# A change to a kernel

A Trainium2 kernel in raw Bass. Each change is traced through the code before it is run; then its result is given, and at the end why.

## The inputs

From the reference program:

~~~python
kernel_name = 'mk_seq_preln_d1_jaxref_r8_34f60e'
_drawn_inputs = setup_inputs
def setup_inputs(seed: int=0):
    np.random.seed(seed)
    _w = jnp.asarray
    def _L0_attn_setup():
        import jax, jax.numpy as jnp
        import numpy as np
        EPS = 1e-05
        NUM_HEADS = 16
        FEATURE_DIM = 16
        CHUNK = 64
        def _phi(x):
            f = x.shape[-1]
            return (x[..., :, None] * x[..., None, :]).reshape(*x.shape[:-1], f * f)
        key = jax.random.key(seed)
        ks = jax.random.split(key, 5)
        b, l, d = (4, 256, 128)
        h, f = (NUM_HEADS, FEATURE_DIM)
        hd = d // h
        scale = 0.02
        return {'hidden_states': jax.random.normal(ks[0], (b, l, d), jnp.float32), 'Wq': jax.random.normal(ks[1], (d, h * f), jnp.float32) * scale, 'Wk': jax.random.normal(ks[2], (d, h * f), jnp.float32) * scale, 'Wv': jax.random.normal(ks[3], (d, h * hd), jnp.float32) * scale, 'Wo': jax.random.normal(ks[4], (h * hd, d), jnp.float32) * scale}
    _L0_attn_in = _L0_attn_setup()
    def _L0_ffn_setup():
        import jax, jax.numpy as jnp
        import numpy as np
        B, S, D, E, K = (4, 256, 128, 8, 2)
        H = 4 * D
        key = jax.random.key(seed)
        ks = jax.random.split(key, 4)
        sc = lambda n: 1.0 / np.sqrt(n)
        return {'x': jax.random.normal(ks[0], (B, S, D), jnp.float32), 'gate_w': jax.random.normal(ks[1], (D, E), jnp.float32) * sc(D), 'gate_b': jnp.zeros((E,), jnp.float32), 'w1': jax.random.normal(ks[2], (E, D, H), jnp.float32) * sc(D), 'b1': jnp.zeros((E, H), jnp.float32), 'w2': jax.random.normal(ks[3], (E, H, D), jnp.float32) * sc(H), 'b2': jnp.zeros((E, D), jnp.float32)}
    _L0_ffn_in = _L0_ffn_setup()
    _d = {'L0_attn_hidden_states': _L0_attn_in['hidden_states'], 'L0_attn_Wq': _L0_attn_in['Wq'], 'L0_attn_Wk': _L0_attn_in['Wk'], 'L0_attn_Wv': _L0_attn_in['Wv'], 'L0_attn_Wo': _L0_attn_in['Wo'], 'L0_ffn_gate_w': _L0_ffn_in['gate_w'], 'L0_ffn_gate_b': _L0_ffn_in['gate_b'], 'L0_ffn_w1': _L0_ffn_in['w1'], 'L0_ffn_b1': _L0_ffn_in['b1'], 'L0_ffn_w2': _L0_ffn_in['w2'], 'L0_ffn_b2': _L0_ffn_in['b2']}
    _x0 = _d['L0_attn_hidden_states']
    _d['L0_attn_hidden_states'] = jax.random.normal(jax.random.fold_in(jax.random.key(seed), 1), (16, 256, 128), dtype=_x0.dtype)
    del _x0
    return _d
def setup_inputs(seed=0):
    import zlib
    import numpy as np
    out = dict(_drawn_inputs(seed))
    spreads = {'L0_ffn_gate_b': (0.0, 0.1), 'L0_ffn_b1': (0.0, 0.1), 'L0_ffn_b2': (0.0, 0.1)}
    factors = {}
    for name, (base, spread) in spreads.items():
        noise = np.random.default_rng([zlib.crc32(name.encode()), seed]).standard_normal(out[name].shape)
        drawn = base * np.exp(spread * noise) if base else spread * noise
        out[name] = jnp.asarray(drawn.astype(out[name].dtype))
    for name, factor in factors.items():
        out[name] = (out[name] * factor).astype(out[name].dtype)
    return out
~~~

## The kernel

This version passes the check below. Parts that the changes do not touch are left out, as marked.

~~~python
import math
import numpy as np
import concourse.bass as bass
from concourse import mybir
from contextlib import ExitStack
def after(engine, semaphore, count):
    if not (isinstance(count, int) and count <= 0):
        engine.wait_ge(semaphore, count)
def attention_moe_kernel(nc, x, Wq, Wk, Wv, Wo, gate_w, gate_b, w1, b1, w2, b2, out):
    fp32 = mybir.dt.float32
    bf16 = mybir.dt.bfloat16
    i32 = mybir.dt.int32
# ... lines 13 to 15 left out
    NB, L, D = x.shape
    P = 128
    NTK = L // P
    H, F, HD = 16, 16, 8
    E, _, FF = w1.shape
    FC = FF // P
# ... lines 22 to 24 left out
    TINY = 1e-30
# ... lines 26 to 40 stand in the diff
    REGION = TOK + P
    PADDED = 3
    NOWHERE = TOK
    TILES = TOK // P + E - 1
    EARLY = NP - 2
# ... lines 46 to 49 left out
    WIDE = WORDS * PACK
# ... lines 51 to 54 left out
    with ctx:
        def sb(name, shape, dt=fp32):
            return ctx.enter_context(nc.sbuf_tensor(name, shape, dt))
        def sem(name):
# ... lines 59 to 65 stand in the diff
        gb_sb = sb("gb_sb", [P, E])
# ... lines 67 to 69 left out
        b1_sb = sb("b1_sb", [P, E * FC])
# ... lines 71 to 76 stand in the diff
        parity_i = sb("parity_i", [P, 1], i32)
        parity = sb("parity", [P, 2])
# ... lines 79 to 81 left out
        base = sb("base", [P, E])
# ... lines 83 to 85 left out
        tile_row = sb("tile_row", [1, WIDE])
        upto = sb("upto", [1, E, E])
        powers = sb("powers", [1, PACK])
        rows = sb("rows", [P, NB, NTK, ROWW])
# ... lines 90 to 92 left out
        rstd1 = sb("rstd1", [P, NB, NTK])
        std1 = sb("std1", [P, NB, NTK])
# ... lines 95 to 103 stand in the diff
        o_sb = sb("o_sb", [P, L // STRIP, NG, 2, HD])
        oT = sb("oT", [P, L])
# ... lines 106 to 108 left out
        raw_x = sb("raw_x", [P, NB, NTK, E])
        raw = sb("raw", [P, NB, NTK, E])
# ... lines 111 to 117 left out
        score = sb("score", [P, PT, E])
# ... lines 119 to 141 left out
        hT = [sb(f"hT{i}", [P, FF]) for i in range(HT)]
# ... lines 143 to 153 stand in the diff
        wk_in = sem("wk_in")
        wq_in = sem("wq_in")
        wo_in = sem("wo_in")
        wv_in = sem("wv_in")
        gate_in = sem("gate_in")
        bias_in = sem("bias_in")
# ... lines 160 to 162 left out
        pool_step = sem("pool_step")
        dve_const = sem("dve_const")
        gate_step = sem("gate_step")
        gate_made = sem("gate_made")
# ... lines 167 to 179 left out
        half_k_ready = [sem(f"half_k_ready{r}") for r in range(2)]
        q_ready = sem("q_ready")
        k_ready = [sem(f"k_ready{r}") for r in range(2)]
        v_done = sem("v_done")
        v_ready = sem("v_ready")
        raw_ready = sem("raw_ready")
        scored = sem("scored")
        squared = sem("squared")
        masked = sem("masked")
        av_done = sem("av_done")
        u_ready = sem("u_ready")
# ... lines 191 to 193 left out
        x2_ready = sem("x2_ready")
# ... lines 195 to 204 left out
        counts_read = sem("counts_read")
# ... lines 206 to 222 left out
        y_begun = sem("y_begun")
# ... lines 224 to 230 stand in the diff
        def pair_of(p, lag):
            return (p - lag) // PAIR if 0 <= p - lag < NB and (p - lag) % PAIR == 0 else None
        def ln1_count(b):
            return b + 1 if b < PAIR else b // PAIR + PAIR
        def of_pair(t, k):
# ... lines 236 to 241 stand in the diff
                skip_runtime_bounds_check_because="the table's entries are clamped to that range")[1]
# ... lines 243 to 251 left out
        def _(sp):
            def load_x(b):
                sp.dma_start(rows[:, b, :, 0:D], x[b].rearrange("(j p) d -> p j d", p=P)).then_inc(x_in[b], 16)
            load_x(0)
            sp.dma_start(gw_sb[:, :], gate_w).then_inc(gate_in, 16)
# ... lines 257 to 268 stand in the diff
            for b in range(6, NB):
# ... lines 270 to 272 left out
            sp.dma_start(b1_rows[:, :], b1.rearrange("e (c f) -> (e c) f", f=P)).then_inc(moe_w, 16)
            sp.dma_start(b2_sb[:, :], b2.rearrange("e n -> (e n)").partition_broadcast(P)).then_inc(moe_w, 16)
            sp.wait_ge(pool_const, 1)
# ... lines 276 to 318 left out
            for t in range(TILES - Y, TILES):
                written(sp, t)
        @block.scalar
# ... lines 322 to 333 stand in the diff
                nc.scalar.activation(expo[:, :, :], shifted[:, :, :], ACT.Exp).then_inc(expo_ready, 1)
            def copy_xnT(b):
                act.wait_ge(tn_done, b + 1)
                after(act, v_done, b - 1)
# ... lines 338 to 360 stand in the diff
            act.wait_ge(dve_const, 2)
            half_keys(0, half_k, half_k_ready[0])
            def first_period():
# ... lines 364 to 368 left out
                act.wait_ge(dve_const, 5)
                place_v(0)
# ... lines 371 to 400 stand in the diff
                act.wait_ge(xwt_done, t + 1)
                after(act, up_done, t - XWT + 1)
                nc.scalar.copy(xwT[t % XWT][:, :], xw_bank[:, 0:P]).then_inc(xwT_ready, 1)
# ... lines 404 to 435 left out
        def _(pool):
# ... lines 437 to 442 stand in the diff
            nc.gpsimd.iota(parity_i[:, :], pattern=[[0, 1]], base=0, channel_multiplier=1).then_inc(pool_step, 1)
            pool.wait_ge(pool_step, 1)
            nc.gpsimd.affine_select(out=ident[:, :], in_=ident[:, :], compare_op=ALU.not_equal, fill=1.0,
# ... lines 446 to 451 stand in the diff
            nc.gpsimd.iota(tile_i[:, :], pattern=[[1, WIDE]], base=0, channel_multiplier=0).then_inc(pool_step, 1)
# ... lines 453 to 463 stand in the diff
                pool.wait_ge(ln1_var, n)
                nc.gpsimd.tensor_tensor(rstd1[:, at, :], ve1[:, at, :], minus_half[:, 0:at.stop - at.start, :],
                                        ALU.pow).then_inc(ln1_rstd, 1)
            def norm2_root(k):
                pool.wait_ge(ln2_stats, PAIR * k + PAIR)
                nc.gpsimd.tensor_scalar_add(of_pair(ve2, k), of_pair(rows, k)[:, :, :, FACTOR],
                                            LN_EPS).then_inc(ln2_var, 1)
                pool.wait_ge(ln2_var, k + 1)
                nc.gpsimd.tensor_tensor(of_pair(rstd2, k), of_pair(ve2, k), minus_half[:, :, :],
                                        ALU.pow).then_inc(ln2_rstd, 1)
            def scatter(b):
                pool.wait_ge(slots_ready, b // PAIR + 1)
# ... lines 476 to 479 left out
                for j in range(NTK):
                    nc.gpsimd.indirect_dma_start(
# ... lines 482 to 490 stand in the diff
            def send_result(t):
                pool.wait_ge(y_ready, t + 1)
                nc.gpsimd.indirect_dma_start(
                    out=out.rearrange("b l d -> (b l) d"),
                    out_offset=bass.IndirectOffsetOnAxis(ap=xr[t % XR][:, IDCOL:IDCOL + 1].bitcast(i32), axis=0),
                    in_=y_sb[t % Y][:, :], in_offset=None,
# ... lines 497 to 524 stand in the diff
# ... lines 525 to 530 left out
        def _(dve):
# ... lines 532 to 558 left out
            dve.wait_ge(pool_step, 2)
            nc.vector.tensor_scalar_add(centre[:, :], ident[:, :], -1.0 / D).then_inc(dve_const, 1)
# ... lines 561 to 586 stand in the diff
                dve.wait_ge(u_ready, b + 1)
                heads = u_sb[:, :, :, :, :].rearrange("p n g r w -> p (n g) r w")
                nc.vector.tensor_scalar_add(den[:, :, :], heads[:, :, :, HD], ATT_EPS).then_inc(den_step, 1)
# ... lines 590 to 592 left out
                nc.vector.tensor_tensor(o_sb[:, :, :, :, :].rearrange("p n g r d -> p (n g) r d"), heads[:, :, :, 0:HD],
                                        rden[:, :, :].unsqueeze(3).broadcast_to([P, NG * L // STRIP, 2, HD]),
                                        ALU.mult).then_inc(den_step, 1)
                dve.wait_ge(den_step, 3 * b + 3)
                after(dve, wo_done, b)
# ... lines 598 to 606 stand in the diff
                for j in range(NTK):
                    ins = nc.vector.bn_stats(stats2[:, b, j, :], rows[:, b, j, 0:D])
                ins.then_inc(ln2_step, 1)
# ... lines 610 to 612 left out
                ins.then_inc(ln2_stats, 1)
# ... lines 614 to 638 left out
            def route_best(k):
                def then(n, ins):
                    logits_then(k, n, ins)
                then(6, nc.vector.reduce_sum(rank[:, :, :], ahead[:, :, :, :], AX.X))
                then(7, nc.vector.scalar_tensor_tensor(out=best[:, :, :], in0=rank[:, :, :], scalar=1.5,
                                                       in1=shared(number1[:, :]), op0=ALU.is_lt, op1=ALU.mult))
# ... lines 645 to 676 left out
            def route_taken(k):
                def then(n, ins):
                    place_then(k, n, ins)
                then(2, nc.vector.tensor_tensor(picked[:, 1, :, :], onehot[:, PT:2 * PT, :], place[:, :, :], ALU.mult))
                then(3, nc.vector.reduce_sum(taken[:, :, :], picked[:, :, :, :], AX.X))
# ... lines 682 to 725 left out
            def tiles_before(parts):
                ntile, step, cum = parts[0:3]
                tabled(nc.vector.tensor_tensor(below[:, :, :], upto[:, :, :],
                                               ntile.unsqueeze(1).broadcast_to([1, E, E]), ALU.mult))
                tabled(nc.vector.reduce_sum(cum, below[:, :, :], AX.X))
            def tiles_passed(parts):
                step, cum, tile_e, skipped = parts[1], parts[2], parts[4], parts[5]
                tabled(nc.vector.tensor_tensor(passed[:, :, :], tile_no[:, :].unsqueeze(2).broadcast_to([1, WIDE, E]),
                                               over_tiles(cum), ALU.is_ge))
                nc.vector.reduce_sum(tile_e, passed[:, :, :], AX.X)
                tabled(nc.vector.tensor_tensor(skipped, passed[:, :, :], over_tiles(step), ALU.mult))
            def tiles_packed(parts):
                tile_e, skipped, skip, weighted = parts[4:8]
                nc.vector.reduce_sum(skip, skipped, AX.X)
                tabled(nc.vector.scalar_tensor_tensor(
                    out=weighted, in0=tile_e.rearrange("p (n k) -> p n k", n=WORDS), scalar=float(E - 1),
                    in1=powers[:, :].unsqueeze(1).broadcast_to([1, WORDS, PACK]), op0=ALU.min, op1=ALU.mult))
            def table_done(parts, w, at):
                skip, weighted, packed, t_row = parts[6:10]
                nc.vector.reduce_sum(packed, weighted, AX.X)
                tabled(nc.vector.tensor_tensor(t_row, skip, at[:, :], ALU.add))
                nc.vector.tensor_scalar(row_i[w][:, :], t_row, float(E * REGION), None, ALU.min)
                nc.vector.tensor_copy(expert_i[w][:, :], packed).then_inc(table_ready[w], 1)
            def first_left(parts):
# ... lines 750 to 759 left out
                nc.vector.tensor_tensor(tile_row_b[:, :], tile_row[:, :], first_b.broadcast_to([1, WIDE]),
# ... lines 761 to 773 stand in the diff
                    half_keys(0, half_k_ready[0], half_k_ready[1])
# ... lines 775 to 788 stand in the diff
                    nc.vector.tensor_scalar(upto[:, :, :], ties[0:1, :, :].rearrange("p a b -> p b a"), 0.0, None, ALU.is_gt)
# ... lines 790 to 806 stand in the diff
                    spread(late)
# ... lines 808 to 823 stand in the diff
            def relu_high(t, e):
                dve.wait_ge(up_done, t + 1)
                after(dve, down_done, t - HT + 1)
                for c in range(FC // 2, FC):
                    at = (c - FC // 2) * P
# ... lines 829 to 892 left out
        def _(pe):
            def mm(o, l, r, start=True, stop=True):
# ... lines 895 to 932 stand in the diff
# ... lines 933 to 935 left out
                for j in range(NTK):
                    last = transpose(p6[:, j * P:(j + 1) * P], xn[b % 2][:, j, :])
                last.then_inc(tn_done, 1)
            def project_q(b):
                pe.wait_ge(xnT_ready, b + 1)
                for g in range(NG):
                    last = mm(p6[:, g * L:(g + 1) * L], wq_sb[:, g * P:(g + 1) * P], xnT[b % 2][:, :])
# ... lines 943 to 975 stand in the diff
                last.then_inc(prefix_done, 1)
            def centre_gate():
# ... lines 978 to 989 stand in the diff
            pe.wait_ge(pool_step, 1)
            stay_busy(6, sc[:, 0, :])
            pe.wait_ge(dve_const, 2)
# ... lines 993 to 997 left out
            project_half(first_k[0], wk_sb, 0, half_k)
# ... lines 999 to 1051 stand in the diff
                transpose(xw_bank[:, 0:P], xw[t % 2][:, :]).then_inc(xwt_done, 1)
            def go_up(t):
# ... lines 1054 to 1060 stand in the diff
                    at = (c % (FC // 2)) * P
                    last = mm(up_bank[t % 2][c // (FC // 2)][:, at:at + P], w1_t[t % W1][:, c * P:(c + 1) * P],
                              xwT[t % XWT][:, :])
                last.then_inc(up_done, 1)
            def go_down(t, e):
# ... lines 1066 to 1068 left out
                if t == 0:
                    pe.wait_ge(u_ready, NB)
                if t == 1:
                    pe.wait_ge(k_ready[1], NB)
                for c in range(FC):
                    last = mm(down_bank[t % 2][:, 0:D], hT[t % HT][:, c * P:(c + 1) * P],
                              w2_sb[:, bass.ds(e * (FC * D) + c * D, D)], start=c == 0, stop=c == FC - 1)
                last.then_inc(down_done, 1)
# ... lines 1077 to 1088 stand in the diff
# ... lines 1089 to 1107 left out
def kernel(**inputs):
    import numpy as _np
    import concourse.bacc as _bacc
    from concourse import mybir as _mybir
# ... lines 1112 to 1119 stand in the diff
    args.append(nc.dram_tensor("out_0", shape, _mybir.dt.float32, kind="ExternalOutput").ap())
# ... lines 1121 to 1123 left out
~~~

## The check

Each version is built for the chip and then run in the instruction-level simulator with its race detector on. The run must end, and the outputs must be finite and agree with the reference within bounds. A version can fail by a data race, a semaphore race, a deadlock, NaN or inf, wrong values, a read of memory that it has not written, or a refusal by the build. The simulator fills memory that was never written with NaN and refuses most reads of bytes that still belong to an earlier tile. The race detector takes semaphore waits and drains, with what follows from them, as order. Queue order serves between TensorE's matmuls and transposes, except in the row-tile case below; on another engine it does not order a compute instruction's write after an earlier compute instruction's read, whatever the distance. It also counts as data races, when nothing orders them, two engines on one PSUM bank and 32-partition quadrant, reads included; two matmuls from different row tiles of one tiling mode into one bank and quadrant; and two Pool instructions in which different Q7 cores both read or both write the same 16 partitions, the cores being counted from each operand's start partition. A wait on an engine's compute instruction covers its earlier compute instructions. Most reads of SBUF or PSUM bytes last written under another tensor's name are refused, padding included.

## Change 1, to the kernel above

~~~diff
--- before.py
+++ after.py
@@ -26,15 +26,21 @@
     Q_SCALE = float(F) ** -0.5
     HG = P // F
     NG = H // HG
-    GROUPS = 4
-    GH = H // GROUPS
     STRIP = 32
     SUB = 16
-    SW = L + P
+    GH = P // STRIP
+    CH = P // 2
+    NK = L // CH
+    PLACE = [(c - 1) % NK for c in range(NK)]
+    MEETS = [(0, L), (0, L - CH), (CH, L - CH), (2 * CH, L - CH)]
+    UNITS = [[(0, 0), (0, 3), (0, 2)], [(0, 1), (1, 1)], [(1, 0), (1, 3), (1, 2)]]
+    NU = len(UNITS)
+    WIDTH = [sum(MEETS[c][1] - MEETS[c][0] for _, c in unit) for unit in UNITS]
     PAIR = 2
     NP = NB // PAIR
     PT = PAIR * NTK
     DE = D + E
+    VW = D // 2 + E
     ROWW = D + 3
     MEAN, FACTOR, IDCOL = D, D + 1, D + 2
     SHIFT = MEAN
@@ -59,7 +65,7 @@
             return ctx.enter_context(nc.semaphore(name))
         wq_sb = sb("wq_sb", [P, H * F])
         wk_sb = sb("wk_sb", [P, H * F])
-        wv_sb = sb("wv_sb", [P, DE])
+        wv_sb = sb("wv_sb", [P, 2, VW])
         wo_sb = sb("wo_sb", [P, DE])
         woT = sb("woT", [P, D])
         gw_sb = sb("gw_sb", [P, E])
@@ -71,6 +77,8 @@
         b2_sb = sb("b2_sb", [P, E * D])
         ident = sb("ident", [P, P])
         centre = sb("centre", [P, P])
+        triangle = sb("triangle", [P, P])
+        causal = sb("causal", [P, CH])
         before = sb("before", [P, P], bf16)
         ones = sb("ones", [P, P], bf16)
         minus_half = sb("minus_half", [P, PAIR, NTK])
@@ -95,9 +103,9 @@
         xn = [sb(f"xn{i}", [P, NTK, D]) for i in range(2)]
         xnT = [sb(f"xnT{i}", [P, L]) for i in range(2)]
         q_sb = [sb(f"q_sb{i}", [P, NG * L]) for i in range(2)]
-        k_sb = [[sb(f"k_sb{i}{r}", [P, NG * L]) for r in range(2)] for i in range(2)]
-        v_ext = [sb(f"v_ext{i}", [P, NTK, 2, H // 2, STRIP]) for i in range(2)]
-        scores = [sb(f"scores{g}", [P, GH, 3, P]) for g in range(GROUPS)]
+        k_sb = [sb(f"k_sb{i}", [P, NG, NK, 2, CH]) for i in range(2)]
+        v_ext = [sb(f"v_ext{i}", [P, NK, H // 2, STRIP]) for i in range(2)]
+        scores = [[sb(f"scores{u}{i}", [P, GH, WIDTH[u]]) for i in range(2 if u < 2 else 1)] for u in range(NU)]
         u_sb = sb("u_sb", [P, L // STRIP, NG, 2, SUB])
         den = sb("den", [P, NG * L // STRIP, 2])
         rden = sb("rden", [P, NG * L // STRIP, 2])
@@ -143,11 +151,15 @@
         y_sb = [sb(f"y_sb{i}", [P, D]) for i in range(Y)]
         sc = ctx.enter_context(nc.psum_tensor("sc", [P, GH, 512], fp32))
         av, p5, p6, p7 = [ctx.enter_context(nc.psum_tensor(n, [P, 512], fp32)) for n in ("av", "p5", "p6", "p7")]
-        projected = p7[:, 0:NTK * DE].rearrange("p (j d) -> p j d", j=NTK)
-        counted = p7[:, NTK * DE:NTK * DE + (PT + 1) * E]
+        values = p7[:, 0:NK * VW].rearrange("p (c d) -> p c d", c=NK)
+        counted = p7[:, NK * VW:NK * VW + (PT + 1) * E]
+        projected = [bank[:, 0:NTK * DE].rearrange("p (j d) -> p j d", j=NTK) for bank in (p5, p7)]
+        def output_bank(b):
+            return projected[0 if b < NB - 2 else 1]
         first_k = [p5[:, 0:L], av[:, 0:L]]
         first_q = [p6[:, 0:L], av[:, L:2 * L]]
         turned, centred, gated = p7[:, 0:D], p7[:, D:DE], p7[:, DE:DE + E]
+        gate_w_at = wv_sb[:, 0, D // 2:VW]
         up_bank = [[sc[:, 0, :], sc[:, 1, :]], [sc[:, 2, :], sc[:, 3, :]]]
         xw_bank = p6[:, :]
         down_bank = [av[:, :], p5[:, :]]
@@ -224,7 +236,7 @@
         y_ready = sem("y_ready")
         y_out = [sem(f"y_out{i}") for i in range(Y)]
         MOE_WEIGHTS = 3 * 16
-        CORE, LATE, TAIL, LOGITS, CHOICE, SEND = 1, 2, 3, 4, 5, 6
+        CORE, LATE, TAIL, LOGITS, CHOICE, SEND = 1, 2, 3, 4, 5, 5
         PERIODS = range(-1, NB + CORE)
         def of(p, lag):
             return p - lag if 0 <= p - lag < NB else None
@@ -236,6 +248,16 @@
             return t[:, PAIR * k:PAIR * k + PAIR]
         def flat(ap):
             return ap.rearrange("p b j -> p (b j)")
+        def unit(b, u):
+            return scores[u][b % len(scores[u])]
+        def diagonal(b, u):
+            if u == 1:
+                return unit(b, u)[:, :, :].rearrange("p c (n t) -> p c n t", n=2)[:, :, :, 0:CH]
+            return unit(b, u)[:, :, L - CH:L + 2 * CH].rearrange("p c (n t) -> p c n t", n=3)
+        def not_after(own):
+            return causal[:, :].unsqueeze(1).unsqueeze(1).broadcast_to(own.shape)
+        def by_chunk(ap):
+            return ap.rearrange("p (g n t) -> p g n t", n=NK, t=CH)
         def loaded(engine, table, most):
             return nc.values_load_multi_w_load_instructions(
                 table, engines=[engine.engine], min_val=0, max_val=most,
@@ -257,12 +279,8 @@
             sp.dma_start(wk_sb[:, :], Wk).then_inc(wk_in, 16)
             sp.dma_start(wq_sb[:, :], Wq).then_inc(wq_in, 16)
             load_x(1)
-            by_half = Wo.rearrange("(g c x) n -> g c x n", g=NG, x=2 * HD)
-            for c in range(GH):
-                for g in range(NG):
-                    at = STRIP * c + 2 * HD * g
-                    sp.dma_start(wo_sb[at:at + 2 * HD, 0:D], by_half[g, c]).then_inc(wo_in, 16)
-            sp.dma_start(wv_sb[:, 0:D], Wv).then_inc(wv_in, 16)
+            sp.dma_start(wo_sb[:, 0:D], Wo).then_inc(wo_in, 16)
+            sp.dma_start(wv_sb[:, :, 0:D // 2], Wv.rearrange("p (r w) -> p r w", r=2)).then_inc(wv_in, 16)
             for b in range(2, 6):
                 load_x(b)
             sp.dma_start(gb_sb[:, :], gate_b.partition_broadcast(P)).then_inc(bias_in, 16)
@@ -322,12 +340,12 @@
         def _(act):
             def copy_gate():
                 act.wait_ge(gate_step, 1)
-                nc.scalar.copy(wv_sb[:, D:DE], centred).then_inc(gate_made, 1)
-            def square(b, g):
-                act.wait_ge(scored, GROUPS * b + g + 1)
-                after(act, av_done, GROUPS * (b - 1) + g + 1)
-                nc.scalar.activation(scores[g][:, :, :, :].rearrange("p c a t -> p c (a t)"), sc[:, :, 0:SW],
-                                     ACT.Square, scale=Q_SCALE).then_inc(squared, 1)
+                nc.scalar.copy(wv_sb[:, :, D // 2:VW], centred.unsqueeze(1).broadcast_to([P, 2, E])).then_inc(gate_made, 1)
+            def square(b, u):
+                act.wait_ge(scored, NU * b + u + 1)
+                after(act, av_done, b - 1 if u < 2 else b)
+                nc.scalar.activation(unit(b, u)[:, :, :], sc[:, :, 0:WIDTH[u]], ACT.Square,
+                                     scale=Q_SCALE).then_inc(squared, 1)
             def exponent(k):
                 act.wait_ge(shifted_ready, k + 1)
                 after(act, onehot_ready, k)
@@ -338,23 +356,24 @@
                 nc.scalar.copy(xnT[b % 2][:, :], p6[:, 0:L]).then_inc(xnT_ready, 1)
             def copy_q(b):
                 act.wait_ge(q_done, b + 1)
-                after(act, scored, GROUPS * (b - 1))
+                after(act, scored, NU * (b - 1))
                 nc.scalar.copy(q_sb[b % 2][:, :], p6[:, :]).then_inc(q_ready, 1)
             def part_k(b):
                 act.wait_ge(k_done, b + 1)
-                after(act, scored, GROUPS * (b - 1))
-                nc.scalar.activation(k_sb[b % 2][0][:, :], p5[:, :], ACT.Copy, scale=parity[:, 0:1]).then_inc(k_ready[0], 1)
+                after(act, scored, NU * (b - 1))
+                nc.scalar.activation(k_sb[b % 2][:, :, :, 0, :], by_chunk(p5[:, :]), ACT.Copy,
+                                     scale=parity[:, 0:1]).then_inc(k_ready[0], 1)
             def place_v(b):
                 act.wait_ge(v_done, b + 1)
-                after(act, av_done, GROUPS * (b - 1))
+                after(act, av_done, b - 1)
                 for r in range(2):
-                    ins = nc.scalar.copy(
-                        v_ext[b % 2][:, :, r, :, SUB * r:SUB * r + HD],
-                        projected[:, :, 0:D].rearrange("p j (x r d) -> p j x r d", r=2, d=HD)[:, :, :, r, :])
+                    half = slice(CH * r, CH * (r + 1))
+                    ins = nc.scalar.copy(v_ext[b % 2][half, :, :, SUB * r:SUB * r + HD],
+                                         values[half, :, 0:D // 2].rearrange("p c (x d) -> p c x d", d=HD))
                 ins.then_inc(v_ready, 1)
             def half_keys(h, done, ready):
                 act.wait_ge(done, 1)
-                nc.scalar.activation(k_sb[0][0][:, h * L:(h + 1) * L], first_k[h], ACT.Copy,
+                nc.scalar.activation(k_sb[0][:, h:h + 1, :, 0, :], by_chunk(first_k[h]), ACT.Copy,
                                      scale=parity[:, 0:1]).then_inc(ready, 1)
             copy_gate()
             copy_xnT(0)
@@ -371,30 +390,28 @@
                 copy_q(1)
                 square(0, 2)
                 part_k(1)
+                copy_xnT(2)
                 place_v(1)
-                square(0, 3)
-                copy_xnT(2)
             for p in PERIODS:
                 new, core, nxt = of(p, 0), of(p, CORE), of(p, -1)
-                choice = pair_of(p, CHOICE)
+                logits = pair_of(p, LOGITS)
                 if core is None:
                     continue
                 if core == 0:
                     first_period()
                     continue
                 square(core, 0)
-                if choice is not None:
-                    exponent(choice)
                 if new is not None:
                     copy_q(new)
+                    part_k(new)
                 square(core, 1)
+                if logits is not None and p < NB:
+                    exponent(logits)
                 square(core, 2)
-                if new is not None:
-                    part_k(new)
-                    place_v(new)
-                square(core, 3)
                 if nxt is not None:
                     copy_xnT(nxt)
+                if new is not None:
+                    place_v(new)
                 if p == NB:
                     exponent(NP - 2)
             def copy_xwT(t):
@@ -437,6 +454,7 @@
             nc.gpsimd.memset(ident[:, :], 0.0)
             nc.gpsimd.memset(before[:, :], 1.0)
             nc.gpsimd.memset(ones[:, :], 1.0)
+            nc.gpsimd.memset(triangle[:, :], 1.0)
             nc.gpsimd.memset(minus_half[:, :, :], -0.5)
             nc.gpsimd.memset(ties[:, :, :], -TINY)
             nc.gpsimd.memset(base[:, :], -float(REGION))
@@ -446,6 +464,8 @@
                                     base=0, pattern=[[-1, P]], channel_multiplier=1).then_inc(pool_step, 1)
             nc.gpsimd.affine_select(out=before[:, :], in_=before[:, :], compare_op=ALU.is_gt, fill=0.0,
                                     base=0, pattern=[[1, P]], channel_multiplier=-1)
+            nc.gpsimd.affine_select(out=triangle[:, :], in_=triangle[:, :], compare_op=ALU.is_ge, fill=0.0,
+                                    base=0, pattern=[[1, P]], channel_multiplier=-1)
             nc.gpsimd.affine_select(out=ties[:, :, :], in_=ties[:, :, :], compare_op=ALU.is_gt, fill=TINY,
                                     base=0, pattern=[[1, E], [-1, E]], channel_multiplier=0)
             nc.gpsimd.iota(number1_i[:, :], pattern=[[1, E]], base=1, channel_multiplier=0)
@@ -453,11 +473,12 @@
             pool.wait_ge(pool_step, 3)
             nc.gpsimd.tensor_copy(number1[:, :], number1_i[:, :])
             nc.gpsimd.tensor_copy(tile_no[:, :], tile_i[:, :])
-            def mask(b, g):
-                pool.wait_ge(squared, GROUPS * b + g + 1)
-                nc.gpsimd.affine_select(out=scores[g][:, :, 0:2, :], in_=scores[g][:, :, 0:2, :],
-                                        compare_op=ALU.is_ge, fill=0.0, base=0,
-                                        pattern=[[0, GH], [0, 2], [1, P]], channel_multiplier=-1).then_inc(masked, 1)
+            def mask(b, u):
+                pool.wait_ge(squared, NU * b + u + 1)
+                if b == 0 and u == 0:
+                    pool.wait_ge(dve_const, 3)
+                own = diagonal(b, u)
+                nc.gpsimd.tensor_tensor(own, own, not_after(own), ALU.mult).then_inc(masked, 1)
             def norm1_root(n, at):
                 pool.wait_ge(ln1_stats, n)
                 nc.gpsimd.tensor_scalar_add(ve1[:, at, :], mv1[:, at, :, 1], LN_EPS).then_inc(ln1_var, 1)
@@ -482,9 +503,13 @@
                         out=region, out_offset=bass.IndirectOffsetOnAxis(ap=slot_i[:, b, j:j + 1], axis=0),
                         in_=rows[:, b, j, :], in_offset=None).then_inc(rows_out[b // (PAIR * EARLY)], 16)
             nc.gpsimd.memset(pad_rows[:, :, :], 0.0)
-            nc.gpsimd.iota(rows[:, :, :, IDCOL].bitcast(i32), pattern=[[L, NB], [P, NTK]], base=0,
+            nc.gpsimd.iota(rows[:, :, 0, IDCOL].bitcast(i32), pattern=[[L, NB]], base=CH, channel_multiplier=1)
+            nc.gpsimd.iota(rows[0:CH, :, 1, IDCOL].bitcast(i32), pattern=[[L, NB]], base=L - CH,
                            channel_multiplier=1).then_inc(pool_step, 1)
             pool.wait_ge(pool_step, 4)
+            nc.gpsimd.iota(rows[CH:P, :, 1, IDCOL].bitcast(i32), pattern=[[L, NB]], base=0,
+                           channel_multiplier=1).then_inc(pool_step, 1)
+            pool.wait_ge(pool_step, 5)
             nc.gpsimd.memset(pad_rows[:, :, IDCOL].bitcast(i32), NOWHERE).then_inc(pool_const, 1)
             for b in range(PAIR):
                 norm1_root(b + 1, slice(b, b + 1))
@@ -497,28 +522,23 @@
                     bounds_check=TOK - 1, oob_is_err=False).then_inc(y_out[t % Y], 16)
             for p in PERIODS:
                 core, send, roots1, logits = of(p, CORE), of(p, SEND), pair_of(p, -3), pair_of(p, LOGITS)
+                if core is None:
+                    continue
                 if p == NB:
                     scatter(send)
-                if core is not None:
-                    mask(core, 0)
-                if p == NB:
-                    scatter(send + 1)
+                if logits is not None:
+                    norm2_root(logits)
+                if roots1 is not None and roots1 > 2:
+                    norm1_root(ln1_count(PAIR * roots1), slice(PAIR * roots1, PAIR * roots1 + PAIR))
+                mask(core, 0)
                 if p == 1:
                     norm1_root(ln1_count(PAIR), slice(PAIR, 2 * PAIR))
-                if roots1 is not None and roots1 > 2:
-                    norm1_root(ln1_count(PAIR * roots1), slice(PAIR * roots1, PAIR * roots1 + PAIR))
-                if core is not None:
-                    mask(core, 1)
-                if logits is not None:
-                    norm2_root(logits)
-                if core is not None:
-                    mask(core, 2)
+                mask(core, 1)
                 if roots1 == 2:
                     norm1_root(ln1_count(2 * PAIR), slice(2 * PAIR, 3 * PAIR))
                 if send is not None and p < NB:
                     scatter(send)
-                if core is not None:
-                    mask(core, 3)
+                mask(core, 2)
             norm2_root(NP - 1)
             scatter(NB - 4)
             scatter(NB - 3)
@@ -561,26 +581,33 @@
             norm1_stats((0,), 1)
             norm1_apply(0)
             norm1_stats((1,), 2)
-            nc.vector.memset(v_ext[0][:, :, :, :, :], 0.0)
+            nc.vector.memset(v_ext[0][:, :, :, :], 0.0)
+            dve.wait_ge(pool_step, 3)
+            for r in range(2):
+                half = slice(CH * r, CH * (r + 1))
+                nc.vector.tensor_copy(causal[half, :], triangle[half, half])
             nc.vector.memset(onehot[:, :, :], 0.0).then_inc(dve_const, 1)
             def part_k(b):
                 dve.wait_ge(k_ready[0], b + 1)
-                after(dve, scored, GROUPS * (b - 1))
-                nc.vector.tensor_scalar(k_sb[b % 2][1][:, :], p5[:, :], parity[:, 1:2], None, ALU.mult).then_inc(k_ready[1], 1)
+                after(dve, scored, NU * (b - 1))
+                nc.vector.tensor_scalar(k_sb[b % 2][:, :, :, 1, :], by_chunk(p5[:, :]), parity[:, 1:2], None,
+                                        ALU.mult).then_inc(k_ready[1], 1)
             def half_keys(h, taken, ready):
                 dve.wait_ge(taken, 1)
-                nc.vector.tensor_scalar(k_sb[0][1][:, h * L:(h + 1) * L], first_k[h], parity[:, 1:2], None,
+                nc.vector.tensor_scalar(k_sb[0][:, h:h + 1, :, 1, :], by_chunk(first_k[h]), parity[:, 1:2], None,
                                         ALU.mult).then_inc(ready, 1)
             def half_queries(h, done, ready):
                 dve.wait_ge(done, 1)
                 nc.vector.tensor_copy(q_sb[0][:, h * L:(h + 1) * L], first_q[h]).then_inc(ready, 1)
             def gate_x(b):
                 dve.wait_ge(v_ready, b + 1)
-                nc.vector.tensor_tensor(raw_x[:, b, :, :], projected[:, :, D:DE],
-                                        std1[:, b, :].unsqueeze(2).broadcast_to([P, NTK, E]),
-                                        ALU.mult).then_inc(raw_ready, 1)
+                for r in range(2):
+                    half = slice(CH * r, CH * (r + 1))
+                    ins = nc.vector.tensor_tensor(raw_x[half, b, :, :], values[half, r::2, D // 2:VW],
+                                                  std1[half, b, :].unsqueeze(2).broadcast_to([CH, NTK, E]), ALU.mult)
+                ins.then_inc(raw_ready, 1)
             def spread(b):
-                dve.wait_ge(av_done, GROUPS * (b + 1))
+                dve.wait_ge(av_done, b + 1)
                 nc.vector.transpose(u_sb[:, :, :, :, :].rearrange("p n g r w -> p g n (r w)"),
                                     av[:, :].rearrange("p (g n w) -> p g n w", g=NG, w=STRIP)).then_inc(u_ready, 1)
             def divide(b):
@@ -598,9 +625,9 @@
                 nc.vector.transpose(oT[:, :], o_sb[:, :, :, :, :].rearrange("p n g r d -> p (n g r d)")).then_inc(oT_ready, 1)
             def residual(b):
                 dve.wait_ge(wo_done, b + 1)
-                nc.vector.tensor_tensor(rows[:, b, :, 0:D], projected[:, :, 0:D], rows[:, b, :, 0:D], ALU.add)
+                nc.vector.tensor_tensor(rows[:, b, :, 0:D], output_bank(b)[:, :, 0:D], rows[:, b, :, 0:D], ALU.add)
                 dve.wait_ge(raw_ready, b + 1)
-                nc.vector.tensor_tensor(raw[:, b, :, :], projected[:, :, D:DE], raw_x[:, b, :, :],
+                nc.vector.tensor_tensor(raw[:, b, :, :], output_bank(b)[:, :, D:DE], raw_x[:, b, :, :],
                                         ALU.add).then_inc(x2_ready, 1)
             def norm2_stats(b):
                 dve.wait_ge(x2_ready, b + 1)
@@ -761,13 +788,7 @@
                                         ALU.add).then_inc(left_ready, 1)
             first, second = table_parts(p6), table_parts(p7)
             for p in PERIODS:
-                if p == NB:
-                    first_counts(first)
-                    tiles_before(first)
-                    tiles_passed(first)
-                    tiles_packed(first)
-                    table_done(first, 0, tile_row)
-                new, late, tail, nxt = of(p, 0), of(p, LATE), of(p, TAIL), of(p, -1)
+                new, core, late, tail, nxt = of(p, 0), of(p, CORE), of(p, LATE), of(p, TAIL), of(p, -1)
                 stats, logits, choice = pair_of(p, -4), pair_of(p, LOGITS), pair_of(p, CHOICE)
                 if p == 0:
                     half_queries(0, half_q, half_q_ready)
@@ -775,14 +796,14 @@
                     norm1_apply(1)
                     dve.wait_ge(gate_step, 2)
                     nc.vector.tensor_copy(woT[:, :], turned).then_inc(gate_made, 1)
-                    nc.vector.memset(v_ext[1][:, :, :, :, :], 0.0).then_inc(dve_const, 1)
+                    nc.vector.memset(v_ext[1][:, :, :, :], 0.0).then_inc(dve_const, 1)
                     dve.wait_ge(gate_step, 3)
                     nc.vector.tensor_copy(wo_sb[:, D:DE], gated).then_inc(gate_made, 1)
                     half_queries(1, q_done, q_ready)
                     dve.wait_ge(dve_const, 4)
                     for i in range(2):
                         for r in range(2):
-                            last = nc.vector.memset(v_ext[i][:, :, r, :, SUB * r + HD:SUB * r + HD + 1], 1.0)
+                            last = nc.vector.memset(v_ext[i][CH * r:CH * (r + 1), :, :, SUB * r + HD:SUB * r + HD + 1], 1.0)
                     last.then_inc(dve_const, 1)
                     half_keys(1, k_ready[0], k_ready[1])
                     dve.wait_ge(pool_step, 3)
@@ -790,17 +811,39 @@
                     nc.vector.tensor_scalar(tile_row[:, :], tile_i[:, :], float(P), None, ALU.mult)
                     norm1_stats((2, 3), ln1_count(2))
                     gate_x(0)
-                if stats is not None and p > 0:
-                    norm1_stats((PAIR * stats, PAIR * stats + 1), ln1_count(PAIR * stats))
                 if tail is not None:
                     residual(tail)
+                if core is not None and core > 0:
+                    gate_x(core)
+                if tail is not None:
                     norm2_stats(tail)
+                if p == NB:
+                    first_counts(first)
+                    tiles_before(first)
+                    tiles_passed(first)
+                    tiles_packed(first)
+                    table_done(first, 0, tile_row)
                 if choice is not None:
                     route_sum(choice)
                     route_score(choice)
                     route_onehot(choice)
                 if nxt is not None and nxt > 1:
                     norm1_apply(nxt)
+                if logits == 0:
+                    dve.wait_ge(bias_in, 16)
+                if logits is not None and p < NB:
+                    route_logits(logits)
+                if new is not None and new > 0:
+                    part_k(new)
+                if choice is not None:
+                    route_place(choice)
+                    route_taken(choice)
+                    route_rows(choice)
+                if logits is not None and p < NB:
+                    route_ahead(logits)
+                    route_best(logits)
+                if stats is not None and p > 0:
+                    norm1_stats((PAIR * stats, PAIR * stats + 1), ln1_count(PAIR * stats))
                 if p == 1:
                     norm1_stats((4, 5), ln1_count(4))
                 if late is not None:
@@ -808,16 +851,6 @@
                     divide(late)
                 if p == NB:
                     first_left(first)
-                if new is not None and new > 0:
-                    part_k(new)
-                    gate_x(new)
-                if choice is not None:
-                    route_place(choice)
-                    route_taken(choice)
-                    route_rows(choice)
-                if logits is not None:
-                    if logits == 0:
-                        dve.wait_ge(bias_in, 16)
                     route_logits(logits)
                     route_ahead(logits)
                     route_best(logits)
@@ -895,38 +928,46 @@
                 return nc.tensor.matmul(o, lhsT=l, rhs=r, start=start, stop=stop)
             def transpose(o, i):
                 return nc.tensor.transpose(o, i, ident[:, :])
-            def score_group(b, g):
-                if b == 0 and g == 0:
+            def pieces(u):
+                at = 0
+                for g, c in UNITS[u]:
+                    lo, hi = MEETS[c]
+                    yield g, c, lo, hi, slice(at, at + hi - lo)
+                    at += hi - lo
+            def score(b, u):
+                if b == 0 and u == 0:
                     pe.wait_ge(half_q_ready, 1)
-                if b == 0 and g < 2:
-                    pe.wait_ge(half_k_ready[g], 1)
-                if g == (2 if b == 0 else 0):
+                    pe.wait_ge(half_k_ready[0], 1)
+                    pe.wait_ge(half_k_ready[1], 1)
+                if u == (1 if b == 0 else 0):
                     pe.wait_ge(q_ready, b + 1)
-                if b == 0 and g >= 2 or b > 0 and g < 2:
-                    pe.wait_ge(k_ready[g % 2], b + 1)
-                after(pe, squared, GROUPS * b + g)
-                q, k, at = q_sb[b % 2], k_sb[b % 2][g % 2], (g // 2) * L
-                for c in range(GH):
-                    strip = slice(STRIP * c, STRIP * (c + 1))
-                    mm(sc[:, c, P:SW], k[strip, at:at + P], q[strip, at:at + L])
-                for c in range(GH):
-                    strip = slice(STRIP * c, STRIP * (c + 1))
-                    last = mm(sc[:, c, 0:P], k[strip, at + P:at + L], q[strip, at + P:at + L])
+                    pe.wait_ge(k_ready[0], b + 1)
+                    pe.wait_ge(k_ready[1], b + 1)
+                after(pe, squared, NU * b + u)
+                for g, c, lo, hi, at in pieces(u):
+                    for n in range(GH):
+                        strip = slice(STRIP * n, STRIP * (n + 1))
+                        last = mm(sc[:, n, at], k_sb[b % 2][strip, g, PLACE[c], :, :].rearrange("p r t -> p (r t)"),
+                                  q_sb[b % 2][strip, g * L + lo:g * L + hi])
                 last.then_inc(scored, 1)
-            def weigh(b, g):
-                gg, r = g // 2, g % 2
-                pe.wait_ge(masked, GROUPS * b + g + 1)
-                if g == 0:
-                    pe.wait_ge(v_ready, b + 1)
-                    after(pe, u_ready, b)
-                v, half = v_ext[b % 2], gg * L
-                for c in range(GH):
-                    mm(av[STRIP * c:STRIP * (c + 1), half:half + L], v[:, 0, r, GH * gg + c, :],
-                       scores[g][:, c, 1:3, :], start=r == 0, stop=False)
-                for c in range(GH):
-                    last = mm(av[STRIP * c:STRIP * (c + 1), half + P:half + L], v[:, 1, r, GH * gg + c, :],
-                              scores[g][:, c, 0, :], start=False, stop=r == 1)
-                last.then_inc(av_done, 1)
+            def weigh(b):
+                pe.wait_ge(v_ready, b + 1)
+                after(pe, u_ready, b)
+                def weigh_piece(u, g, c, lo, hi, at):
+                    for n in range(GH):
+                        ins = mm(av[STRIP * n:STRIP * (n + 1), g * L + lo:g * L + hi],
+                                 v_ext[b % 2][:, PLACE[c], GH * g + n, :], unit(b, u)[:, n, at], start=c == 0, stop=c == 1)
+                    return ins
+                both = list(pieces(1))
+                pe.wait_ge(masked, 2 * (NU * b + 1))
+                for piece in pieces(0):
+                    weigh_piece(0, *piece)
+                pe.wait_ge(masked, 2 * (NU * b + 2))
+                weigh_piece(1, *both[0])
+                pe.wait_ge(masked, 2 * (NU * b + 3))
+                for piece in pieces(2):
+                    weigh_piece(2, *piece)
+                weigh_piece(1, *both[1]).then_inc(av_done, 1)
             def transpose_xn(b):
                 pe.wait_ge(xn_ready, b + 1)
                 if b == 1:
@@ -943,33 +984,41 @@
                 last.then_inc(q_done, 1)
             def project_k(b):
                 after(pe, k_ready[1], b)
+                after(pe, x2_ready, b - 2)
                 for g in range(NG):
                     last = mm(p5[:, g * L:(g + 1) * L], wk_sb[:, g * P:(g + 1) * P], xnT[b % 2][:, :])
                 last.then_inc(k_done, 1)
             def project_half(out, weight, h, done):
                 mm(out, weight[:, h * P:(h + 1) * P], xnT[0][:, :]).then_inc(done, 1)
             def project_v(b):
-                after(pe, x2_ready, b - 2)
                 after(pe, raw_ready, b)
+                after(pe, counts_read, (b - CHOICE) // PAIR + 1)
                 if b == 0:
                     pe.wait_ge(gate_made, 3)
                     pe.wait_ge(wv_in, 16)
-                for j in range(NTK):
-                    last = mm(projected[:, j, :], xnT[b % 2][:, j * P:(j + 1) * P], wv_sb[:, :])
+                for c in range(NK):
+                    for r in range(2):
+                        last = mm(values[CH * r:CH * (r + 1), c, :], xnT[b % 2][:, c * CH:(c + 1) * CH], wv_sb[:, r, :])
                 last.then_inc(v_done, 1)
             def project_o(b):
                 pe.wait_ge(oT_ready, b + 1)
                 after(pe, x2_ready, b)
-                after(pe, raw_ready, min(b + 3, NB))
-                after(pe, counts_read, min((b + LATE - CHOICE) // PAIR, NP - 3) + 1)
+                if b < NB - 2:
+                    pe.wait_ge(k_ready[1], b + LATE + 1)
+                else:
+                    pe.wait_ge(raw_ready, NB)
+                    pe.wait_ge(counts_read, EARLY)
                 if b == 0:
                     pe.wait_ge(gate_made, 3)
                 for j in range(NTK):
-                    last = mm(projected[:, j, :], oT[:, j * P:(j + 1) * P], wo_sb[:, :])
+                    last = mm(output_bank(b)[:, j, :], oT[:, j * P:(j + 1) * P], wo_sb[:, :])
                 last.then_inc(wo_done, 1)
             def prefix(k):
                 pe.wait_ge(onehot_ready, k + 1)
-                pe.wait_ge(x2_ready, min(PAIR * k + CHOICE - TAIL + 1, NB) if k < NP - 2 else NB)
+                if k < NP - 2:
+                    pe.wait_ge(raw_ready, PAIR * k + CHOICE)
+                else:
+                    pe.wait_ge(x2_ready, NB)
                 mm(counted, before[:, :], onehot[:, PT:2 * PT + 1, :], stop=False)
                 for n in range(1, PT + 1):
                     last = mm(counted, ones[:, :], onehot[:, PT - n:2 * PT + 1 - n, :], start=False, stop=n == PT)
@@ -978,12 +1027,12 @@
                 pe.wait_ge(gate_in, 16)
                 mm(centred, centre[:, :], gw_sb[:, :]).then_inc(gate_step, 1)
             def turn_output():
-                pe.wait_ge(wo_in, GH * NG * 16)
+                pe.wait_ge(wo_in, 16)
                 pe.wait_ge(gate_made, 1)
                 transpose(turned, wo_sb[:, 0:D]).then_inc(gate_step, 1)
             def gate_output():
                 pe.wait_ge(gate_made, 2)
-                mm(gated, woT[:, :], wv_sb[:, D:DE]).then_inc(gate_step, 1)
+                mm(gated, woT[:, :], gate_w_at).then_inc(gate_step, 1)
             def stay_busy(n, bank):
                 for _ in range(n):
                     mm(bank, ones[:, :], ones[:, :].unsqueeze(1).broadcast_to([P, 4, P]))
@@ -999,53 +1048,45 @@
             pe.wait_ge(wq_in, 16)
             project_half(first_q[0], wq_sb, 0, half_q)
             def first_period():
-                score_group(0, 0)
+                score(0, 0)
                 turn_output()
                 project_half(first_k[1], wk_sb, 1, k_done)
                 gate_output()
                 project_half(first_q[1], wq_sb, 1, q_done)
                 transpose_xn(1)
-                score_group(0, 1)
+                score(0, 1)
                 project_q(1)
                 project_v(0)
-                score_group(0, 2)
+                score(0, 2)
                 project_k(1)
                 project_v(1)
-                score_group(0, 3)
-                weigh(0, 0)
-                weigh(0, 1)
                 transpose_xn(2)
             for p in PERIODS:
-                new, core, late, tail = of(p, 0), of(p, CORE), of(p, LATE), of(p, TAIL)
-                nxt, choice = of(p, -1), pair_of(p, CHOICE)
+                new, core, late, nxt = of(p, 0), of(p, CORE), of(p, LATE), of(p, -1)
+                choice = pair_of(p, CHOICE)
                 if core is None:
                     continue
                 if core == 0:
                     first_period()
                     continue
-                score_group(core, 0)
-                if tail is not None:
-                    project_o(tail)
-                if new is not None and new > 0:
+                score(core, 0)
+                if new is not None:
                     project_q(new)
-                score_group(core, 1)
-                if late is not None:
-                    weigh(late, 2)
-                    weigh(late, 3)
-                score_group(core, 2)
-                if new is not None and new > 0:
                     project_k(new)
+                else:
+                    weigh(late)
+                score(core, 1)
                 if choice is not None:
                     prefix(choice)
-                if new is not None and new > 0:
+                if new is not None:
+                    weigh(late)
+                score(core, 2)
+                if new is not None:
                     project_v(new)
-                if nxt is not None and nxt > 0:
+                if nxt is not None:
                     transpose_xn(nxt)
-                if p == NB:
-                    stay_busy(5, p5[:, :])
-                score_group(core, 3)
-                weigh(core, 0)
-                weigh(core, 1)
+                if new is not None:
+                    project_o(late)
             def transpose_xw(t):
                 pe.wait_ge(xw_ready, t + 1)
                 after(pe, xwT_ready, t)
@@ -1054,7 +1095,7 @@
                 pe.wait_ge(w1_in[t % W1], 16 * (t // W1 + 1))
                 pe.wait_ge(xwT_ready, t + 1)
                 if t == 0:
-                    pe.wait_ge(squared, GROUPS * NB)
+                    pe.wait_ge(squared, NU * NB)
                 after(pe, hT_low, t - 1)
                 after(pe, hT_high, t - 1)
                 for c in range(FC):
@@ -1077,12 +1118,11 @@
             pe.wait_ge(moe_w, MOE_WEIGHTS)
             pe.wait_ge(left_ready, 1)
             nc.tensor.transpose(xw_bank[:, 0:E * FC], b1_rows[:, :], ident[0:E * FC, 0:E * FC]).then_inc(b1_done, 1)
+            pe.wait_ge(x2_ready, NB - 2)
+            stay_busy(3, p5[:, :])
             project_o(NB - 2)
-            stay_busy(3, p5[:, :])
-            weigh(NB - 1, 2)
             e = experts(pe, 0)
-            weigh(NB - 1, 3)
-            stay_busy(5, p5[:, :])
+            weigh(NB - 1)
             pe.wait_ge(b1_ready, 1)
             transpose_xw(0)
             transpose_xw(1)
@@ -1112,8 +1152,13 @@
     from concourse.bass_utils import run_bass_kernel_spmd as _run
     nc = _bacc.Bacc("TRN2", target_bir_lowering=False, num_devices=1)
     arrays, args = {}, []
+    laid = dict(inputs)
+    D, H, HD, GH = 128, 16, 8, 4
+    laid['L0_attn_hidden_states'] = _np.roll(_np.asarray(inputs['L0_attn_hidden_states']), -64, axis=1)
+    laid['L0_attn_Wv'] = _np.asarray(inputs['L0_attn_Wv']).reshape(D, H // 2, 2, HD).transpose(0, 2, 1, 3).reshape(D, D)
+    laid['L0_attn_Wo'] = _np.asarray(inputs['L0_attn_Wo']).reshape(2, GH, 2 * HD, D).transpose(1, 0, 2, 3).reshape(D, D)
     for name in _INS:
-        a = _np.ascontiguousarray(inputs[name])
+        a = _np.ascontiguousarray(laid[name])
         arrays[f"in_{name}"] = a
         args.append(nc.dram_tensor(f"in_{name}", a.shape, _mybir.dt.from_np(a.dtype), kind="ExternalInput").ap())
     shape = inputs[_INS[0]].shape
~~~

### Trace

1. The diff, in order.
   - Constants: GROUPS goes; CH=64, NK=4, PLACE, MEETS, UNITS, NU=3, WIDTH and VW=72 come in, and SEND becomes 5.
   - Buffers: `wv_sb` [P,2,72]; new `triangle` and `causal`; `k_sb` merged to [P,2,4,2,64]; `v_ext` [P,4,8,32]; `scores` per unit (two buffers for units 0 and 1, one for unit 2).
   - PSUM: `values` and `counted` in p7; outputs in p5 or p7.
   - Helpers: `unit`, `diagonal`, `not_after`, `by_chunk`.
   - SP: Wo in one DMA, Wv in one.
   - ScalarE: `square` per unit, key and value placement, new order.
   - Pool: `triangle`; `mask` by multiply; three id iotas; new order.
   - VectorE: `causal`, `gate_x` by halves, `spread` wait, `residual` bank, new order.
   - TensorE: `score`, whole-head `weigh`, `project_v` by chunk, `project_o`, `prefix`, new order and tail.
   - Host: roll by -64, Wv and Wo permuted.

2. Geometry. Rolling by -64 puts original chunk c at place (c-1)%4, so PLACE = [3,0,1,2]. Queries at or after chunk 0 sit at columns 0..255, those for chunk 1 at 0..191, for chunk 2 at 64..191, for chunk 3 at 128..191. MEETS gives exactly these. WIDTH is 256+64+128=448, 192+192=384, 448. Each fits the 512-column bank of `sc`.

3. Does `diagonal` pick the right columns? In unit 0, chunk 0's own queries are at 192..255, chunk 3 occupies 256..319, and chunk 2 starts at 320 with its own queries 320..383. `L - CH:L + 2 * CH` is 192..383 in three runs of 64. In unit 1 each 192-wide piece starts with its own 64. The selection holds. `causal[half, :] = triangle[half, half]` keeps query >= key in each partition half.

4. Who writes `causal` before Pool reads it? VectorE waits `pool_step` 3, which covers the earlier affine_select of `triangle`, then copies. The next `memset(onehot...)` raises `dve_const`; the later v_ext[1] memset is followed by a wait for 4, so onehot's is count 3. `pool.wait_ge(dve_const, 3)` covers the copies.

5. Row ids. Tile 0 gets 64+p. Tile 1 gets 192+p for p<64, and 0+(p-64) above. These are the original positions under the roll. The third iota starts at partition 64, where cores are counted anew, and `pool.wait_ge(pool_step, 4)` precedes it. Order and values are right.

6. Values. `values[CH*r:CH*(r+1), c, :]` has M=64 at start partition 0 or 64. Partition half r holds parity-r heads of chunk place c. `gate_x` reads `values[half, r::2, D//2:VW]`: place 2j+r for half r, which is position 128j+64r+t. That agrees with the layout of `rows`. p7 use is 288+40=328 columns of 512.

7. Does the shared `av` bank lose partial sums? The Trainium skill's PSUM page says a starting matmul clears written bits for the bank on the quadrants it writes, not data. `weigh` runs (0,0) start, (0,3), (0,2), (0,1), then (1,0) start, (1,3), (1,2), (1,1). The g=0 group is complete before g=1 starts. Each n writes its own quadrant. The sums survive.

8. Does the `scores` reuse wait suffice? `square(b,u)` waits `av_done` b-1 for double buffers and b for unit 2. `weigh` raises `av_done` once, on its last matmul, so b means `weigh(b-1)` has ended. Unit 2 of image b therefore needs `weigh(b-1)` complete.

9. Next is `masked`. The producer: `nc.gpsimd.tensor_tensor(own, own, not_after(own), ALU.mult).then_inc(masked, 1)`, one instruction per call, one increment. The Pool loop calls `mask(core, 0)`, `mask(core, 1)`, `mask(core, 2)` once per period with a core. That is 3 per image and 48 in all.
   The consumer: `pe.wait_ge(masked, 2 * (NU * b + 1))`, then `2 * (NU * b + 2)`, then `2 * (NU * b + 3)`. For b=0: 2, 4, 6. For b=15: 92, 94, 96. The waits count two increments per unit. Could another engine supply the second? The old wait was `GROUPS * b + g + 1` with one increment per group, and the diff adds no other increment on `masked`. Nothing printed supplies it.

10. Does the doubled count merely delay, or stop? Period p=2: core=1, late=0, new=2. TensorE order is `score(1,0)`, `project_q(2)`, `project_k(2)`, `score(1,1)`, `weigh(0)`, then `score(1,2)`.
    Reaching that point: `score(1,0)` needs `squared` 3, which the first period supplies; `score(1,1)` needs `squared` 4, from `square(1,0)`, whose `after(act, av_done, 0)` is skipped. So TensorE arrives at `weigh(0)`, barring a stall in left-out lines.
    By then Pool can have done mask(0,0), mask(0,1), mask(0,2), mask(1,0), mask(1,1), so `masked` reaches at most 5. The first two waits, 2 and 4, pass. The third wants 6.

11. What would raise it to 6? mask(1,2) waits `squared` >= 3*1+2+1=6. `square(1,2)` waits `scored` >= 6, from `score(1,2)`, which stands on the TensorE queue behind `weigh(0)`. It also waits `av_done` >= 1, raised by the end of `weigh(0)`. Both legs close a cycle: `weigh(0)` → mask(1,2) → square(1,2) → `weigh(0)`. TensorE issues in program order, and the Trainium skill's TensorE page allows only weight loads to be pulled ahead, so `score(1,2)` cannot overtake.

12. Remaining places. VectorE's `spread(0)` waits `av_done` 1 and stops with the rest. Even without the cycle, `weigh(15)` would want 96 where 48 exist. `project_o` into p5 is guarded by `k_ready[1]` b+3, so VectorE's key read has ended; `project_k` returns the guard with `x2_ready` b-2. `prefix` waits `raw_ready` before touching p7. Wo is now one DMA and `turn_output` waits 16, which matches. SBUF growth is about 10 KiB (`scores` 9216 bytes, `triangle` and `causal` 768); the total cannot be formed from the printed lines.

13. Weighing: layout, mask geometry and bank guards follow through. The `masked` count does not: the third wait of `weigh(0)` needs a sixth increment that only work behind it, and its own completion, can produce. This is met on every schedule in period 2, before any output is stored. No race was found on the way there; a space refusal is possible but unsupported. The forecast is a hang.

Verdict before the run: it deadlocks (chance of passing: 3 in 100).

### Result

The version deadlocked.

~~~text
DeadlockException: Deadlock detected!
simulate(): machine quiescent with 64 timeline(s) still parked — deadlock:
  core 0 I-2241: parked on SemWait { wait: SyncWait { sync_type: semaphore, id: 161, ant_name: Some("squared"), wait_mode: sem_ge_imm, wait_value: Some(6), wait_reg: None }, receive_overhead_ns: 35 }
  core 0 I-2776: parked on SemWait { wait: SyncWait { sync_type: semaphore, id: 163, ant_name: Some("av_done"), wait_mode: sem_ge_imm, wait_value: Some(1), wait_reg: None }, receive_overhead_ns: 7 }
[cut]
~~~

## Trying a fix

Steps 9 to 11 found this. `squared` 6 is the Pool wait in `mask(1, 2)`; `av_done` 1 is most likely `spread(0)`, since `square(1, 2)` would stop first at `scored` 6. The message is cut before any `masked` 6. The repair must count one increment per unit.

~~~diff
--- before.py
+++ after.py
@@ -960,10 +960,10 @@
                     return ins
                 both = list(pieces(1))
-                pe.wait_ge(masked, 2 * (NU * b + 1))
+                pe.wait_ge(masked, NU * b + 1)
                 for piece in pieces(0):
                     weigh_piece(0, *piece)
-                pe.wait_ge(masked, 2 * (NU * b + 2))
+                pe.wait_ge(masked, NU * b + 2)
                 weigh_piece(1, *both[0])
-                pe.wait_ge(masked, 2 * (NU * b + 3))
+                pe.wait_ge(masked, NU * b + 3)
                 for piece in pieces(2):
                     weigh_piece(2, *piece)
~~~

`weigh(0)` now waits for 1, 2 and 3, all supplied by the masks of image 0 in period 1, and `weigh(15)` ends at 48, the total made. Each wait still follows the mask of the unit read, so no race comes with it. The space total is unchanged. The risk is a second fault in later periods, in the tail or in left-out lines, which the early stop hid; the printed guards there appear to hold. Chance of passing: 80 in 100.

The patched version passed the check.

The run confirms that one increment per unit meets the check, in the later periods and the tail too; the patched version was not run on a chip. The patch cures the fault: each wait still covers the mask of the unit that it guards, and no part of the change is given up. All three waits were edited together, so none was tested alone. No other printed wait on `masked` needs mending.

## Why change 1 failed

The deciding rule comes from the code: a wait must not ask for more than instructions that do not depend on it can supply. Before the change, `GROUPS * b + g + 1` matched one increment per group, so each wait asked only for the mask of the group about to be read. The semaphore cycle is in the program itself, so a chip would hang too (not run); the Trainium skill's page on debugging hangs lists unsatisfiable semaphore waits as a cause.

The trace in hindsight. The forecast of a hang was right, and steps 9 to 11 decided it.

Step 12 is false in part: "`prefix` waits `raw_ready` before touching p7" holds only for `k < NP - 2`; with NP 8, k of 6 and 7 wait for `x2_ready` 16. The remaining counts recompute: 48 increments against 96, 328 columns in p7, 9216 and 768 bytes.

Step 10 rested on left-out lines for reaching `weigh(0)`, and the patched version, which differs only in the three counts, bears it out. Step 12's space doubt is settled, since the version was built and simulated. The patched version shows that the layout, `causal` and bank order reviewed in steps 2 to 8 met the check.

To carry over. When a change alters how many increments a producer makes per unit of work, or the count that a consumer asks for, recount each consumer's wait against the producer for the first and the last items, and check whether a missing increment can come only from work that depends on that wait, or from no instruction at all.
